# Scaling rows of the normalised adjacency built from per-node columns, with the first two node products interleaved into the preparation of B

A Trainium2 kernel in raw Bass, reviewed for correctness before it was run.

## The reference

~~~python
import numpy as np
import jax
import jax.numpy as jnp
def _softmax(x, axis=-1):
    return jax.nn.softmax(x, axis=axis)
def _gelu(x):
    return jax.nn.gelu(x, approximate=True)
def _silu(x):
    return jax.nn.silu(x)
def _sigmoid(x):
    return jax.nn.sigmoid(x)
def _layernorm(x, axis=-1, eps=1e-05):
    m = jnp.mean(x, axis=axis, keepdims=True)
    v = jnp.var(x, axis=axis, keepdims=True)
    return (x - m) / jnp.sqrt(v + eps)
def _scatter_add(tgt, idx, src, axis=0):
    return tgt.at[idx].add(src)
def _segment_sum(src, seg, n):
    return jax.ops.segment_sum(src, seg, n)
kernel_name = 'mk_adj_preln_d1_adj_r2_1bcdfb'
def setup_inputs(seed: int=0):
    np.random.seed(seed)
    _w = jnp.asarray
    def _rec_inputs():
        import jax
        import jax.numpy as jnp
        _gk = jax.random.key(seed)
        x = 7.22e-05 + 1 * jax.random.normal(jax.random.fold_in(_gk, 1), (64, 128, 1024), jnp.float32)
        _a = jax.random.bernoulli(jax.random.fold_in(_gk, 2), 0.015625, (128, 128))
        _a = jnp.logical_or(_a, jnp.swapaxes(_a, -1, -2))
        _a = jnp.logical_or(_a, jnp.eye(128, dtype=bool))
        _af = _a.astype(jnp.float32)
        _af = _af * jax.random.uniform(jax.random.fold_in(_gk, 3), (128, 128), jnp.float32, 0.05, 0.27663)
        adj = _af
        return (x, adj)
    x, adj = _rec_inputs()
    def _L0_gnn_setup():
        import jax, jax.numpy as jnp
        import numpy as np
        N, B, T = (1024, 16, 128)
        key = jax.random.key(seed)
        k1, k2, k3, k4 = jax.random.split(key, 4)
        x = jax.random.normal(k1, (B, T, N), dtype=jnp.float32)
        weight = jax.random.normal(k2, (T, T), dtype=jnp.float32) * (1.0 / np.sqrt(T))
        bias = jax.random.normal(k3, (T,), dtype=jnp.float32) * 0.01
        u = jax.random.uniform(k4, (N * N, 2), dtype=jnp.float32, minval=1e-06, maxval=1.0 - 1e-06)
        gumbel = -jnp.log(-jnp.log(u))
        return {'x': x, 'weight': weight, 'bias': bias, 'gumbel': gumbel}
    _L0_gnn_all = _L0_gnn_setup()
    _L0_gnn_in = {k: v for k, v in _L0_gnn_all.items() if k in ('bias', 'gumbel')}
    del _L0_gnn_all
    return {'x': x, 'adj': adj, 'L0_gnn_bias': _L0_gnn_in['bias'], 'L0_gnn_gumbel': _L0_gnn_in['gumbel']}
def reference(x, adj, L0_gnn_bias, L0_gnn_gumbel):
    import jax
    import jax.numpy as jnp
    def _L0_gnn_ref(x, weight, bias, gumbel):
        import jax, jax.numpy as jnp
        import numpy as np
        N, B, T = (1024, 16, 128)
        xp = jnp.transpose(x, (2, 0, 1))
        n = xp.shape[0]
        xs = jax.lax.stop_gradient(xp)
        x_avg = xs.mean(axis=1)
        x_norm = x_avg / jnp.maximum(jnp.linalg.norm(x_avg, axis=-1, keepdims=True), 1e-12)
        sim = (x_norm @ x_norm.T + 1.0) * 0.5
        sim_flat = sim.reshape(-1)
        score0 = sim_flat + gumbel[:, 0]
        score1 = 1.0 - sim_flat + gumbel[:, 1]
        adj = (score0 > score1).astype(xp.dtype).reshape(n, n)
        adj_sym = jnp.clip(adj + adj.T, 0.0, 1.0)
        nmask = jnp.clip(adj_sym + jnp.eye(n, dtype=xp.dtype), 0.0, 1.0)
        common = nmask @ nmask.T
        max_common = common.max()
        valid = adj_sym * (common > 1.0).astype(xp.dtype) > 0
        struct = jnp.where(valid, common / max_common * common, 0.0)
        W = adj * struct
        deg = W.sum(axis=0)
        dinv = jnp.where(deg > 0, deg ** (-0.5), 0.0)
        Wn = dinv[:, None] * W * dinv[None, :]
        xw = jnp.einsum('nbt,to->nbo', xp, weight)
        out = jnp.einsum('sd,sbt->dbt', Wn, xw) + bias
        return jnp.transpose(out, (1, 2, 0))
    h = jnp.maximum(_layernorm(x, axis=-1), 0.0)
    x = x + _L0_gnn_ref(h, adj, L0_gnn_bias, L0_gnn_gumbel)
    return x
_drawn_inputs = setup_inputs
def setup_inputs(seed=0):
    import zlib
    import numpy as np
    out = dict(_drawn_inputs(seed))
    spreads = {}
    factors = {'L0_gnn_bias': 6.086, 'L0_gnn_gumbel': 8.0}
    for name, (base, spread) in spreads.items():
        noise = np.random.default_rng([zlib.crc32(name.encode()), seed]).standard_normal(out[name].shape)
        drawn = base * np.exp(spread * noise) if base else spread * noise
        out[name] = jnp.asarray(drawn.astype(out[name].dtype))
    for name, factor in factors.items():
        out[name] = (out[name] * factor).astype(out[name].dtype)
    return out
~~~

## The kernel before

This version passed the check below.

Parts that the change does not touch are left out, as marked.

~~~python
from contextlib import ExitStack
import concourse.bass as bass
from concourse import mybir
def bass_preln_graph_layer(
    nc: bass.Bass,
    x: bass.AP,
    adj: bass.AP,
    bias: bass.AP,
    gumbel: bass.AP,
    out: bass.AP,
):
    fp32 = mybir.dt.float32
    fp16 = mybir.dt.float16
    int32 = mybir.dt.int32
    ALU = mybir.AluOpType
    ACT = mybir.ActivationFunctionType
    AX = mybir.AxisListType
    B, T, N = x.shape
    P = 128
    NB = N // P
    HALF = 512
    GROUPS = B // 4
    STREAMED = 3
    G_RING = 6
    LN_EPS = 1e-5
    NORM_EPS = 1e-12
    W_TOP = 2.0 ** 9
    H_UP = 2.0 ** 10
    B_UP = 2.0 ** 12
    C_DOWN = 1.0 / 8
    A_ONE = C_DOWN ** 2
    TINY = 1e-18
    EXPONENT = 0x7F800000
# ... lines 34 to 37 left out
    with ctx:
        def sb(name, shape, dt=fp32):
            return ctx.enter_context(nc.sbuf_tensor(name, shape, dt))
        def sem(name):
            return ctx.enter_context(nc.semaphore(name))
# ... lines 43 to 61 left out
               xring_f[:, 2 * N:4 * N], nm_f[:, 0:2 * N]]
        sim_h = [region_a[:, s, :] for s in (0, 1)]
        one_m = [region_a[:, s, :] for s in (2, 3)]
        score0 = [region_a[:, s, :] for s in (4, 5)]
        score1 = [region_a[:, s, :] for s in (6, 7)]
        x_sum = xring[:, 4, :]
        x_nrm = xring[:, 5, :]
        x_sq = xring[:, 6, :]
        diag_n = xring[:, 7, :]
        xw_uf = xw_u[:, :, :, :].rearrange("p k a n -> p (k a n)").bitcast(fp32)
        a_hi = adj_m
        a_lo = goutf.bitcast(fp16).rearrange("p (a n) -> p a n", n=N)
        h32_first = [xw_uf[:, N:2 * N], xw_uf[:, 2 * N:3 * N], rs_row[:, :]]
        h32_later = [region_a[:, k, :] for k in range(STREAMED)]
        h16 = [hring[:, k, :].bitcast(fp16).rearrange("p (a n) -> p a n", n=N) for k in range(STREAMED)]
        c_row = gout[:, 0, :]
        diag_d = gout[:, 1, :]
        s_row = gout[:, 2, :]
        pow_row = gout[:, 2, :]
        dinv_b = gout[:, 3, 0:HALF].bitcast(fp16).rearrange("p (a n) -> p a n", n=P)
        w_in = gout[:, 3, 0:P]
        w_t = gout[:, 3, P:2 * P]
        w_s = sb("w_s", [P, P])
        w16 = sb("w16", [P, 2, P], fp16)
        ones16 = sb("ones16", [P, 2], fp16)
        ident = sb("ident", [P, P])
        ident16 = sb("ident16", [P, P], fp16)
        ones = sb("ones", [P, P])
        bias_c = sb("bias_c", [P, 1])
        l1 = sb("l1", [P, 1])
        w_pow = sb("w_pow", [P, 1])
        w_up = sb("w_up", [P, 1])
        w_back = sb("w_back", [P, 1])
        stats = sb("stats", [P, 2, 4, 2, 6])
        mv = sb("mv", [P, 2, 4, 2])
        ve4 = sb("ve4", [P, 2, 4])
        sd = sb("sd", [P, 2, 4])
        y0 = sb("y0", [P, 2, 4])
        nt = sb("nt", [P, 2, 4])
        rstd = sb("rstd", [P, 2, 4])
        nmr = sb("nmr", [P, 2, 4])
        threes = sb("threes", [P, 4])
        zeros = sb("zeros", [P, 4])
        wait_pad = sb("wait_pad", [P, 1])
        col_v = sb("col_v", [P, NB])
        col_s = sb("col_s", [P, NB])
        col_y = sb("col_y", [P, NB])
        col_t = sb("col_t", [P, NB])
        rnorm = sb("rnorm", [P, NB])
        dinv = sb("dinv", [P, NB])
        dinv_up = sb("dinv_up", [P, NB])
        psum = ctx.enter_context(nc.psum_tensor("psum", [P, 8 * HALF], fp32))
        big = [psum[:, 0:N], psum[:, N:2 * N]]
        xwp = [psum[:, 2 * N:3 * N], psum[:, 3 * N:4 * N]]
        sum_ps = big[0]
        wt_ps = big[1][:, 0:P]
        ws_ps = big[1][:, HALF:HALF + P]
        norm_ps = big[1][:, 0:NB]
        deg_ps = xwp[0][:, 0:NB]
        sym_ps = big + xwp
        consts = sem("consts")
        w_loaded = sem("w_loaded")
        bias_loaded = sem("bias_loaded")
        w_turned = sem("w_turned")
        w_scaled = sem("w_scaled")
        w_back_turned = sem("w_back_turned")
        w_ready = sem("w_ready")
        x_loaded = [sem(f"x_loaded{s}") for s in range(16)]
        g_loaded = [sem(f"g_loaded{s}") for s in range(G_RING)]
        dve_step = sem("dve_step")
        pool_step = sem("pool_step")
        stats_made = sem("stats_made")
        mv_made = sem("mv_made")
        ve_made = sem("ve_made")
        sd_made = sem("sd_made")
# ... lines 137 to 158 left out
        sym_done = sem("sym_done")
        nm_even = sem("nm_even")
        nm_odd = sem("nm_odd")
        common_done = sem("common_done")
        sq_common = sem("sq_common")
        more_than_one = sem("more_than_one")
        a_made = sem("a_made")
        deg_done = sem("deg_done")
        degv_made = sem("degv_made")
        degs_made = sem("degs_made")
        dinv_made = sem("dinv_made")
        s_done = sem("s_done")
        ahi_made = sem("ahi_made")
        alo_pool = sem("alo_pool")
        alo_dve = sem("alo_dve")
        dinvb_made = sem("dinvb_made")
        diagd_made = sem("diagd_made")
        drow_done = sem("drow_done")
        srow_made = sem("srow_made")
        crow_made = sem("crow_made")
        rrow_made = sem("rrow_made")
        b_made = sem("b_made")
        bhi_made = sem("bhi_made")
        blo_dve = sem("blo_dve")
        blo_pool = sem("blo_pool")
        p_stats = sem("p_stats")
        p_mv = sem("p_mv")
        p_ve = sem("p_ve")
        p_sd = sem("p_sd")
        p_y0 = sem("p_y0")
        p_rstd = sem("p_rstd")
        p_h = sem("p_h")
        p_hlo = sem("p_hlo")
        p_xw = sem("p_xw")
        p_hi = sem("p_hi")
# ... lines 194 to 198 left out
        block = ctx.enter_context(nc.Block())
        def cached_xw(g, part):
            at = (g * 2 + part) * N
            return cache[:, bass.ds(at, N)]
        @block.sync
        def _(sp):
# ... lines 205 to 211 left out
            for s in range(2, 16):
                load_x(s, s // 4, s % 4)
            sp.dma_start(bias_c[:, :], bias.rearrange("(p a) -> p a", a=1)).then_inc(bias_loaded, 16)
            with sp.Fori(1, GROUPS // 4) as it:
                for s in range(16):
# ... lines 217 to 249 left out
        def _(pool):
            step = [0]
            def link(ins):
                step[0] += 1
                ins.then_inc(pool_step, 1)
                pool.wait_ge(pool_step, step[0])
            link(nc.gpsimd.memset(ident[:, :], 0.0))
            link(nc.gpsimd.affine_select(out=ident[:, :], in_=ident[:, :], compare_op=ALU.not_equal, fill=1.0,
                                         base=0, pattern=[[-1, P]], channel_multiplier=1))
            nc.gpsimd.tensor_copy(ident16[:, :], ident[:, :]).then_inc(consts, 1)
            link(nc.gpsimd.memset(ones16[:, :], 1.0))
            nc.gpsimd.memset(ones[:, :], 1.0).then_inc(consts, 1)
            link(nc.gpsimd.memset(threes[:, :], 3.0))
            link(nc.gpsimd.memset(zeros[:, :], 0.0))
            nc.gpsimd.memset(pool_sum, 0.0).then_inc(pool_added, 1)
            def newton(q, kk, y_ready, count, signal, base):
                pool.wait_ge(y_ready, count)
                y, v, t, r, m = y0[:, q, 0:kk], ve4[:, q, 0:kk], nt[:, q, 0:kk], rstd[:, q, 0:kk], nmr[:, q, 0:kk]
                nc.gpsimd.tensor_tensor(t, y, y, ALU.mult).then_inc(pool_step, 1)
                pool.wait_ge(pool_step, base + 1)
                nc.gpsimd.tensor_tensor(t, t, v, ALU.mult).then_inc(pool_step, 1)
                pool.wait_ge(pool_step, base + 2)
                nc.gpsimd.tensor_tensor(t, threes[:, 0:kk], t, ALU.subtract).then_inc(pool_step, 1)
                pool.wait_ge(pool_step, base + 3)
                nc.gpsimd.tensor_tensor(r, y, t, ALU.mult).then_inc(pool_step, 1)
                pool.wait_ge(pool_step, base + 4)
                nc.gpsimd.tensor_tensor(m, mv[:, q, 0:kk, 0], r, ALU.mult).then_inc(pool_step, 1)
                pool.wait_ge(pool_step, base + 5)
                nc.gpsimd.tensor_tensor(m, zeros[:, 0:kk], m, ALU.subtract).then_inc(signal, 1)
            base1 = step[0]
            def add(it, u, k):
                pool.wait_ge(h_made, it * 16 + (4 * u + k + 1))
                pool.wait_ge(pool_added, it * 8 + (2 * u + k + 1))
                nc.gpsimd.tensor_tensor(pool_sum, pool_sum, h1[(4 * u + k) % 8], ALU.add).then_inc(pool_added, 1)
            def pass1(it, first):
                for u in range(4):
                    newton(u % 2, 4, y0_made, it * 4 + (u + 1), rstd_made, it * 20 + (base1 + 5 * u))
# ... lines 287 to 292 left out
            add(GROUPS // 4 - 1, 3, 1)
            for i in range(NB):
                pool.wait_ge(onem_made, i + 1)
                pool.wait_ge(g_loaded[i % G_RING], 16 * (i // G_RING + 1))
                if i >= 2:
                    pool.wait_ge(adj_made, i - 1)
                nc.gpsimd.tensor_tensor(score1[i % 2], one_m[i % 2], gum[i % G_RING][:, 1:2 * N:2],
                                        ALU.add).then_inc(score1_made, 1)
            base2 = base1 + 5 * GROUPS
            newton(0, STREAMED, p_y0, 1, p_rstd, base2)
            for i in range(NB - 1):
                pool.wait_ge(ahi_made, i + 1)
                nc.gpsimd.tensor_tensor(a_lo[:, i, :], a_m[:, i, :], a_hi[:, i, :],
                                        ALU.subtract).then_inc(alo_pool, 1)
            pool.wait_ge(deg_done, 1)
            pool.wait_ge(dinv_made, 1)
            for j in range(NB):
                last = nc.gpsimd.tensor_tensor(diag_d[:, j * P:(j + 1) * P], ident[:, :],
                                               dinv[:, j:j + 1].to_broadcast([P, P]), ALU.mult)
            last.then_inc(diagd_made, 1)
            for i in range(0, NB, 2):
                pool.wait_ge(bhi_made, i + 1)
                nc.gpsimd.tensor_tensor(b_lo[:, i, :], a_m[:, i, :], b_hi[:, i, :],
                                        ALU.subtract).then_inc(blo_pool, 1)
            with pool.Fori(1, GROUPS) as g:
                newton(0, STREAMED, p_y0, g + 1, p_rstd, g * 5 + base2)
        @block.scalar
        def _(act):
            def normalise(x_tile, h_tile, q, k, signal):
                ins = nc.scalar.activation(h_tile, x_tile, ACT.Relu, bias=nmr[:, q, k:k + 1],
                                           scale=rstd[:, q, k:k + 1])
                if signal is not None:
                    ins.then_inc(signal, 1)
            def root(q, kk, signal):
                nc.scalar.activation(sd[:, q, 0:kk], ve4[:, q, 0:kk], ACT.Sqrt).then_inc(signal, 1)
            def hi_cached(g, u):
                act.wait_ge(xw_done, g + 1)
                nc.scalar.activation(cached_xw(g, 0), xwp[u], ACT.Copy).then_inc(hi_made, 1)
            act.wait_ge(ve_made, 1)
            root(0, 4, sd_made)
            def pass1(it, first, last):
                for u in range(4):
                    g = it * 4 + u
                    act.wait_ge(rstd_made, g + 1)
                    for k in range(4):
                        if not (first and u < 2):
                            if k < 2:
                                act.wait_ge(pool_added, g * 2 + (k - 2))
                            else:
                                act.wait_ge(h_used if k == 2 else xw_done, g * 2 - 3 if k == 2 else g - 1)
                        normalise(x1[4 * u + k], h1[(4 * u + k) % 8], u % 2, k, h_made)
                    if not (last and u == 3):
                        act.wait_ge(ve_made, g + 2)
                        root((u + 1) % 2, 4, sd_made)
                    if not (first and u == 0):
# ... lines 348 to 351 left out
            pass1(GROUPS // 4 - 1, False, True)
            act.wait_ge(xsum_made, 1)
            nc.scalar.activation(x_sq, x_sum, ACT.Square).then_inc(sq_made, 1)
            hi_cached(GROUPS - 1, 1)
            act.wait_ge(normv_made, 1)
            nc.scalar.activation(col_s[:, :], col_v[:, :], ACT.Sqrt).then_inc(norms_made, 1)
            for i in range(NB):
                act.wait_ge(sim_done, i + 1)
                if i >= 2:
                    act.wait_ge(score0_made, i - 1)
                nc.scalar.activation(sim_h[i % 2], big[i % 2], ACT.Copy, scale=0.5, bias=0.5).then_inc(simh_made, 1)
                act.wait_ge(simh_made, i + 1)
                if i >= 2:
                    act.wait_ge(score1_made, i - 1)
                nc.scalar.activation(one_m[i % 2], sim_h[i % 2], ACT.Copy, scale=-1.0, bias=1.0).then_inc(onem_made, 1)
            for i in range(0, NB, 2):
                act.wait_ge(sym_done, i + 1)
                nc.scalar.activation(nm_m[:, i, :], sym_ps[i % 4], ACT.Sign).then_inc(nm_even, 1)
            def normalise_streamed(x_tile, h32, k):
                normalise(x_tile, h32, 0, k, None)
                normalise(x_tile, h16[k][:, 0, :], 0, k, p_h)
            def high_a(i):
                act.wait_ge(a_made, i + 1)
                nc.scalar.activation(a_hi[:, i, :], a_m[:, i, :], ACT.Copy).then_inc(ahi_made, 1)
            for i in range(NB):
                act.wait_ge(common_done, i + 1)
                nc.scalar.activation(a_m[:, i, :], big[i % 2], ACT.Square, scale=C_DOWN).then_inc(sq_common, 1)
                if i == 0:
                    act.wait_ge(p_ve, 1)
                    root(0, STREAMED, p_sd)
                if i >= 1:
                    high_a(i - 1)
                    k = (i - 1) // 2
                    if i == 1:
                        act.wait_ge(p_rstd, 1)
                    if i % 2 == 1 and k < STREAMED:
                        normalise(x1[k], h32_first[k], 0, k, None)
                    elif k < STREAMED:
                        normalise(x1[k], h16[k][:, 0, :], 0, k, p_h)
            high_a(NB - 1)
            def hi_streamed(n, k, src=xwp[1]):
                act.wait_ge(p_xw, n + 1)
                nc.scalar.activation(xw_u[:, k, 0, :], src, ACT.Copy, scale=1.0 / H_UP).then_inc(p_hi, 1)
            hi_streamed(0, 0)
            act.wait_ge(degv_made, 1)
            nc.scalar.activation(col_s[:, :], col_v[:, :], ACT.Sqrt).then_inc(degs_made, 1)
            act.wait_ge(s_done, 1)
            nc.scalar.activation(s_row, big[0], ACT.Copy, bias=1e-20).then_inc(srow_made, 1)
            for i in range(NB):
                act.wait_ge(b_made, i + 1)
                nc.scalar.activation(b_hi[:, i, :], a_m[:, i, :], ACT.Copy).then_inc(bhi_made, 1)
            hi_streamed(1, 1, xwp[0])
            hi_streamed(2, 2)
            def pass2(it, us):
                for u in us:
                    g = it * 2 + u
                    act.wait_ge(p_ve, g + 2)
                    root(0, STREAMED, p_sd)
                    act.wait_ge(p_rstd, g + 2)
                    for k in range(STREAMED):
                        act.wait_ge(p_xw, g * 3 + (k + 1))
                        normalise_streamed(x1[4 * ((u + 1) % 2) + k], h32_later[k], k)
                    for k in range(STREAMED):
                        act.wait_ge(main_done, g * 4 + (k + 1))
                        hi_streamed(g * 3 + (k + 3), k)
            with act.Fori(0, GROUPS // 2 - 1) as it:
                pass2(it, (0, 1))
            pass2(GROUPS // 2 - 1, (0,))
        @block.vector
        def _(dve):
            step = [0]
            def link(ins):
                step[0] += 1
                ins.then_inc(dve_step, 1)
                dve.wait_ge(dve_step, step[0])
            def moments(x_tile, q, k, signal):
                nc.vector.bn_stats(stats[:, q, k, 0, :], x_tile[:, 0:HALF])
                nc.vector.bn_stats(stats[:, q, k, 1, :], x_tile[:, HALF:N]).then_inc(signal, 1)
            def variance(q, kk, up, stats_sem, n_stats, mv_sem, n_mv, ve_sem):
                dve.wait_ge(stats_sem, n_stats)
                nc.vector.memset(wait_pad[:, :], 0.0)
                for k in range(kk):
                    last = nc.vector.bn_aggr(mv[:, q, k, :], stats[:, q, k, :, :])
                last.then_inc(mv_sem, 1)
                dve.wait_ge(mv_sem, n_mv)
                nc.vector.tensor_scalar(ve4[:, q, 0:kk], mv[:, q, 0:kk, 1], LN_EPS, 4.0 / up ** 2, ALU.add,
                                        ALU.mult).then_inc(ve_sem, 1)
            def lo_cached(g, u):
                dve.wait_ge(hi_made, g + 1)
                nc.vector.tensor_tensor(cached_xw(g, 1), xwp[u], cached_xw(g, 0), ALU.subtract).then_inc(lo_made, 1)
            def tile_moments(it, u, k):
                dve.wait_ge(x_loaded[4 * u + k], it * 16 + 16)
# ... lines 444 to 454 left out
            link(nc.vector.tensor_scalar(w_back[:, :], w_pow[:, :], 1.0 / W_TOP, None, ALU.mult))
            nc.vector.tensor_scalar(w_t, wt_ps, w_up[:, 0:1], None, ALU.mult).then_inc(w_scaled, 1)
            dve.wait_ge(w_back_turned, 1)
            link(nc.vector.tensor_copy(w_s[:, :], ws_ps))
            link(nc.vector.tensor_copy(w16[:, 0, :], w_s[:, :]))
            nc.vector.tensor_tensor(w16[:, 1, :], w_s[:, :], w16[:, 0, :], ALU.subtract).then_inc(w_ready, 1)
            def pass1(it, first, last):
                for u in range(4):
                    g = it * 4 + u
# ... lines 464 to 496 left out
            for j in range(NB):
                last = nc.vector.tensor_scalar(diag_n[:, j * P:(j + 1) * P], ident[:, :], rnorm[:, j:j + 1], None,
                                               ALU.mult)
            last.then_inc(diagn_made, 1)
            lo_cached(GROUPS - 2, 0)
            lo_cached(GROUPS - 1, 1)
            dve.wait_ge(rnrow_done, 1)
            dve.wait_ge(xsum_made, 1)
            nc.vector.tensor_tensor(x_nrm, x_sum, big[1], ALU.mult).then_inc(xnrm_made, 1)
            def make_score0(i):
                dve.wait_ge(simh_made, i + 1)
# ... lines 508 to 519 left out
            for i in range(1, NB, 2):
                dve.wait_ge(sym_done, i + 1)
                nc.vector.tensor_scalar(nm_m[:, i, :], sym_ps[i % 4], 1.0, None, ALU.min).then_inc(nm_odd, 1)
            LOADS1 = 16 * (GROUPS // 4)
            def streamed_moments(q, nth, k, signal):
# ... lines 525 to 532 left out
            for i in range(NB):
                dve.wait_ge(sq_common, i + 1)
                nc.vector.scalar_tensor_tensor(out=a_m[:, i, :], in0=a_m[:, i, :], scalar=A_ONE, in1=a_m[:, i, :],
                                               op0=ALU.is_gt, op1=ALU.mult).then_inc(more_than_one, 1)
                dve.wait_ge(more_than_one, i + 1)
                nc.vector.tensor_tensor(a_m[:, i, :], a_m[:, i, :], adj_m[:, i, :], ALU.mult).then_inc(a_made, 1)
                if i == 0:
                    dve.wait_ge(p_sd, 1)
                    nc.vector.reciprocal(y0[:, 0, 0:STREAMED], sd[:, 0, 0:STREAMED]).then_inc(p_y0, 1)
                if i >= 2 and i % 2 == 0:
                    low_h(i // 2 - 1, h32_first[i // 2 - 1], i // 2 - 1)
            dve.wait_ge(ahi_made, NB)
            nc.vector.tensor_tensor(a_lo[:, NB - 1, :], a_m[:, NB - 1, :], a_hi[:, NB - 1, :],
                                    ALU.subtract).then_inc(alo_dve, 1)
            dve.wait_ge(deg_done, 1)
            nc.vector.tensor_copy(col_v[:, :], deg_ps).then_inc(degv_made, 1)
            dve.wait_ge(degs_made, 1)
            link(nc.vector.tensor_scalar(col_y[:, :], col_s[:, :], TINY, None, ALU.max))
            link(nc.vector.reciprocal(dinv[:, :], col_y[:, :]))
            dve.wait_ge(degv_made, 1)
            refine(col_v[:, :], dinv[:, :])
            nc.vector.scalar_tensor_tensor(out=dinv[:, :], in0=col_v[:, :], scalar=0.0, in1=dinv[:, :],
                                           op0=ALU.is_gt, op1=ALU.mult).then_inc(dinv_made, 1)
            def lo_streamed(n, k, src=xwp[1]):
                dve.wait_ge(p_hi, n + 1)
                nc.vector.scalar_tensor_tensor(out=xw_u[:, k, 1, :], in0=src, scalar=1.0 / H_UP,
                                               in1=xw_u[:, k, 0, :], op0=ALU.mult, op1=ALU.subtract).then_inc(p_lo, 1)
            dve.wait_ge(dinv_made, 1)
            dve.wait_ge(deg_done, 1)
            for i in range(NB):
                nc.vector.tensor_scalar(dinv_b[:, i, :], ones[:, :], dinv[:, i:i + 1], None,
                                        ALU.mult).then_inc(dinvb_made, 1)
            link(nc.vector.tensor_scalar(dinv_up[:, :], dinv[:, :], B_UP, None, ALU.mult))
            lo_streamed(0, 0)
            def prepare(u, nth, g):
                for k in range(STREAMED):
                    streamed_moments((u + 1) % 2, nth, k, p_stats)
                variance(0, STREAMED, H_UP, p_stats, g * 3 + 6, p_mv, g + 2, p_ve)
            prepare(0, 0, 0)
            dve.wait_ge(srow_made, 1)
            nc.vector.tensor_scalar(c_row.bitcast(int32), s_row.bitcast(int32), -1, EXPONENT, ALU.bitwise_xor,
                                    ALU.bitwise_and).then_inc(crow_made, 1)
            dve.wait_ge(crow_made, 1)
            def scale_block(i):
                nc.vector.scalar_tensor_tensor(out=a_m[:, i, :], in0=a_m[:, i, :], scalar=dinv_up[:, i:i + 1], in1=c_row,
                                               op0=ALU.mult, op1=ALU.mult).then_inc(b_made, 1)
            scale_block(0)
            for i in range(1, NB, 2):
                scale_block(i)
                if i + 1 < NB:
                    scale_block(i + 1)
                dve.wait_ge(bhi_made, i + 1)
                nc.vector.tensor_tensor(b_lo[:, i, :], a_m[:, i, :], b_hi[:, i, :],
                                        ALU.subtract).then_inc(blo_dve, 1)
            link(nc.vector.tensor_scalar(pow_row.bitcast(int32), s_row.bitcast(int32), EXPONENT, None,
                                         ALU.bitwise_and))
            dve.wait_ge(drow_done, 1)
            nc.vector.scalar_tensor_tensor(out=rs_row[:, :], in0=pow_row, scalar=0.5 / B_UP, in1=big[1],
                                           op0=ALU.mult, op1=ALU.mult).then_inc(rrow_made, 1)
            lo_streamed(1, 1, xwp[0])
            lo_streamed(2, 2)
            dve.wait_ge(bias_loaded, 16)
            dve.wait_ge(rrow_made, 1)
            def finish(it, s, first):
                g, k = it * 2 + s // 4, s % 4
                dve.wait_ge(main_done, g * 4 + (k + 1))
                if not (first and s < 4):
                    dve.wait_ge(out_stored[k], g * 16)
                nc.vector.scalar_tensor_tensor(out=gout[:, k, :], in0=big[k % 2], scalar=w_back[:, 0:1],
                                               in1=rs_row[:, :], op0=ALU.mult, op1=ALU.mult).then_inc(scaled, 1)
                dve.wait_ge(x_loaded[s], it * 16 + (LOADS1 + 16))
                dve.wait_ge(scaled, g * 4 + (k + 1))
                nc.vector.scalar_tensor_tensor(out=gout[:, k, :], in0=gout[:, k, :], scalar=bias_c[:, 0:1],
                                               in1=x1[s], op0=ALU.add, op1=ALU.add).then_inc(out_made, 1)
            def pass2(it, first, last):
                for u in range(2):
                    g = it * 2 + u
                    more = not (last and u == 1)
                    if more:
                        if not (first and u == 0):
                            prepare(u, it if u == 0 else it + 1, g)
                        dve.wait_ge(p_sd, g + 2)
                        nc.vector.reciprocal(y0[:, 0, 0:STREAMED], sd[:, 0, 0:STREAMED]).then_inc(p_y0, 1)
                    for k in range(4):
                        finish(it, 4 * u + k, first)
# ... lines 618 to 627 left out
        def _(pe):
            pe.wait_ge(consts, 2)
            pe.wait_ge(w_loaded, 16)
            nc.tensor.transpose(wt_ps, w_in, ident[:, :]).then_inc(w_turned, 1)
            pe.wait_ge(w_scaled, 1)
            nc.tensor.transpose(ws_ps, w_t, ident[:, :]).then_inc(w_back_turned, 1)
            pe.wait_ge(w_ready, 1)
            def make_xw(dst, h_tile, signal):
                for j in range(NB):
                    mm = nc.tensor.matmul(dst[:, j * P:(j + 1) * P], h_tile[:, j * P:(j + 1) * P], w_s[:, :],
                                          start=True, stop=True)
                mm.then_inc(signal, 1)
            def pass1(it, first, last):
                for u in range(4):
                    g = it * 4 + u
                    for k in (2, 3):
                        h_tile = h1[(4 * u + k) % 8]
                        pe.wait_ge(h_made, g * 4 + (k + 1))
                        for c in range(0, N, HALF):
                            mm = nc.tensor.matmul(sum_ps[:, c:c + HALF], ident[:, :], h_tile[:, c:c + HALF],
                                                  start=(first and u == 0 and k == 2),
                                                  stop=(last and u == 3 and k == 3), skip_group_check=True)
                        mm.then_inc(h_used, 1)
                    if not (first and u < 2):
                        pe.wait_ge(lo_made, g - 1)
                    make_xw(xwp[u % 2], h_tile, xw_done)
            pass1(0, True, False)
# ... lines 655 to 664 left out
            for j in range(NB):
                mm = nc.tensor.matmul(norm_ps[:, j:j + 1], x_sq[:, j * P:(j + 1) * P], ones[:, 0:1],
                                      start=True, stop=True)
            mm.then_inc(norm_done, 1)
            spread(big[1], diag_n, diagn_made, rnrow_done)
            pe.wait_ge(xnrm_made, 1)
            for i in range(NB):
                if i >= 2:
                    pe.wait_ge(simh_made, i - 1)
                for c in range(0, N, HALF):
                    mm = nc.tensor.matmul(big[i % 2][:, c:c + HALF], x_nrm[:, i * P:(i + 1) * P],
                                          x_nrm[:, c:c + HALF], start=True, stop=True)
                mm.then_inc(sim_done, 1)
            pe.wait_ge(adj_made, NB)
            pe.wait_ge(simh_made, NB)
            pe.wait_ge(lo_made, GROUPS)
            for i in range(NB):
                if i >= 4:
                    pe.wait_ge(nm_odd if i % 2 else nm_even, i // 2 - 1)
                dst = sym_ps[i % 4]
                for c in range(0, N, HALF):
# ... lines 686 to 690 left out
                nc.tensor.matmul(dst[:, i * P:(i + 1) * P], ident16[:, :], ident16[:, :],
                                 start=False, stop=True, skip_group_check=True).then_inc(sym_done, 1)
            def degree(i):
                pe.wait_ge(alo_pool if i < NB - 1 else alo_dve, i + 1 if i < NB - 1 else 1)
                for part in (a_hi, a_lo):
                    for j in range(NB):
# ... lines 697 to 699 left out
                return mm
            pe.wait_ge(nm_even, 3)
            for i in range(NB):
                if i >= 2:
                    pe.wait_ge(sq_common, i - 1)
                for kb in range(NB):
                    if i == 0:
                        pe.wait_ge(nm_odd if kb % 2 else nm_even, kb // 2 + 1)
                    for c in range(0, N, HALF):
                        mm = nc.tensor.matmul(big[i % 2][:, c:c + HALF], nm_m[:, kb, i * P:(i + 1) * P],
                                              nm_m[:, kb, c:c + HALF], start=(kb == 0), stop=(kb == NB - 1))
                mm.then_inc(common_done, 1)
                if i >= 3:
                    degree(i - 3)
            def xw_streamed(n, k, n_out, dst=xwp[1]):
                pe.wait_ge(p_hlo, n + 1)
                if n_out is not None:
                    pe.wait_ge(p_lo, n_out)
                pairs = ((0, 0), (0, 1), (1, 0))
                for j in range(NB):
                    for a, b in pairs:
                        mm = nc.tensor.matmul(dst[:, j * P:(j + 1) * P], h16[k][:, a, j * P:(j + 1) * P],
                                              w16[:, b, :], start=((a, b) == pairs[0]), stop=((a, b) == pairs[-1]))
                mm.then_inc(p_xw, 1)
            degree(NB - 3)
            xw_streamed(0, 0, None)
            degree(NB - 2)
            degree(NB - 1).then_inc(deg_done, 1)
            pe.wait_ge(sq_common, NB)
            for i in range(NB):
                pe.wait_ge(dinvb_made, i + 1)
                for c in range(0, N, HALF):
                    mm = nc.tensor.matmul(big[0][:, c:c + HALF], dinv_b[:, i, :], a_hi[:, i, c:c + HALF],
                                          start=(i == 0), stop=(i == NB - 1))
            mm.then_inc(s_done, 1)
            xw_streamed(1, 1, None, xwp[0])
            spread(big[1], diag_d, diagd_made, drow_done)
            xw_streamed(2, 2, 1)
            def node_product(g, k, hi, lo, first):
                dst = big[k % 2]
                for j in range(NB):
                    if first:
                        pe.wait_ge(bhi_made, j + 1)
                        pe.wait_ge(blo_dve if j % 2 else blo_pool, j // 2 + 1)
                    for xw, parts in ((hi, (b_hi, b_lo)), (lo, (b_hi,))):
                        for part in parts:
                            for c in range(0, N, HALF):
                                mm = nc.tensor.matmul(dst[:, c:c + HALF], xw[:, j * P:(j + 1) * P],
                                                      part[:, j, c:c + HALF],
                                                      start=(j == 0 and xw is hi and part is b_hi),
                                                      stop=(j == NB - 1 and xw is lo))
                mm.then_inc(main_done, 1)
            def pass2(it, first, last):
                for u in range(2):
                    g = it * 2 + u
                    for k in range(4):
                        opening = first and u == 0
                        if opening and k < 2:
                            pe.wait_ge(rrow_made if k else srow_made, 1)
                        else:
                            pe.wait_ge(scaled, g * 4 + (k - 1))
                        if k < STREAMED:
                            pe.wait_ge(p_lo, g * 3 + (k + 1))
                            node_product(g, k, xw_u[:, k, 0, :], xw_u[:, k, 1, :], opening and k == 0)
                        else:
                            node_product(g, k, cached_xw(g, 0), cached_xw(g, 1), False)
                        if k >= 1 and not (last and u == 1):
                            xw_streamed(g * 3 + (k + 2), k - 1, g * 3 + (k + 2))
            pass2(0, True, False)
            with pe.Fori(1, GROUPS // 2 - 1) as it:
                pass2(it, False, False)
            pass2(GROUPS // 2 - 1, False, True)
_INS = ['x', 'adj', 'L0_gnn_bias', 'L0_gnn_gumbel']
_OUTS = [((64, 128, 1024), 'float32')]
def kernel(**inputs):
    import numpy as _np
    import concourse.bacc as _bacc
    from concourse import mybir as _mybir
    from concourse.bass_utils import run_bass_kernel_spmd as _run
    nc = _bacc.Bacc("TRN2", target_bir_lowering=False, num_devices=1)
    arrays, args = {}, []
    for name in _INS:
        a = _np.ascontiguousarray(inputs[name])
        arrays[f"in_{name}_dram"] = a
        args.append(nc.dram_tensor(f"in_{name}_dram", a.shape, _mybir.dt.from_np(a.dtype), kind="ExternalInput").ap())
    for i, (shape, dtype) in enumerate(_OUTS):
        dt = _mybir.dt.from_np(_np.dtype(dtype))
        args.append(nc.dram_tensor(f"out_{i}_dram", shape, dt, kind="ExternalOutput").ap())
# ... lines 788 to 792 left out
~~~

## The change

The column sums that choose each node's power-of-two scale are computed as a `[P, NB]` column by thin matmuls, where a full broadcast row was computed before. Scale and back-scale are derived on those small columns. They are broadcast across partitions by a bf16 ones-by-diagonal product (`c_ps`) and an fp32 `spread` (`r_ps`), both in `xwp[0]`. The second streamed tile is projected earlier, and the first two tiles' `b_hi` products start as soon as each block of `b_hi` exists; the `b_lo` products follow, so TensorE waits less.

~~~diff
--- before.py
+++ after.py
@@ -10,8 +10,9 @@
     out: bass.AP,
 ):
     fp32 = mybir.dt.float32
     fp16 = mybir.dt.float16
+    bf16 = mybir.dt.bfloat16
     int32 = mybir.dt.int32
     ALU = mybir.AluOpType
     ACT = mybir.ActivationFunctionType
     AX = mybir.AxisListType
@@ -73,13 +74,11 @@
         a_lo = goutf.bitcast(fp16).rearrange("p (a n) -> p a n", n=N)
         h32_first = [xw_uf[:, N:2 * N], xw_uf[:, 2 * N:3 * N], rs_row[:, :]]
         h32_later = [region_a[:, k, :] for k in range(STREAMED)]
         h16 = [hring[:, k, :].bitcast(fp16).rearrange("p (a n) -> p a n", n=N) for k in range(STREAMED)]
-        c_row = gout[:, 0, :]
-        diag_d = gout[:, 1, :]
-        s_row = gout[:, 2, :]
-        pow_row = gout[:, 2, :]
-        dinv_b = gout[:, 3, 0:HALF].bitcast(fp16).rearrange("p (a n) -> p a n", n=P)
+        diag_c = gout[:, 1, 0:HALF].bitcast(bf16)
+        diag_r = gout[:, 2, :]
+        ones_b = gout[:, 3, 0:P // 2].bitcast(bf16)
         w_in = gout[:, 3, 0:P]
         w_t = gout[:, 3, P:2 * P]
         w_s = sb("w_s", [P, P])
         w16 = sb("w16", [P, 2, P], fp16)
@@ -109,16 +108,23 @@
         col_t = sb("col_t", [P, NB])
         rnorm = sb("rnorm", [P, NB])
         dinv = sb("dinv", [P, NB])
         dinv_up = sb("dinv_up", [P, NB])
+        dinv16 = sb("dinv16", [P, NB], fp16)
+        s_col = sb("s_col", [P, NB])
+        c_col = sb("c_col", [P, NB])
+        r_col = sb("r_col", [P, NB])
         psum = ctx.enter_context(nc.psum_tensor("psum", [P, 8 * HALF], fp32))
         big = [psum[:, 0:N], psum[:, N:2 * N]]
         xwp = [psum[:, 2 * N:3 * N], psum[:, 3 * N:4 * N]]
         sum_ps = big[0]
         wt_ps = big[1][:, 0:P]
         ws_ps = big[1][:, HALF:HALF + P]
         norm_ps = big[1][:, 0:NB]
         deg_ps = xwp[0][:, 0:NB]
+        s_ps = xwp[0][:, HALF:HALF + NB]
+        c_ps = xwp[0]
+        r_ps = xwp[0]
         sym_ps = big + xwp
         consts = sem("consts")
         w_loaded = sem("w_loaded")
         bias_loaded = sem("bias_loaded")
@@ -170,13 +176,15 @@
         s_done = sem("s_done")
         ahi_made = sem("ahi_made")
         alo_pool = sem("alo_pool")
         alo_dve = sem("alo_dve")
-        dinvb_made = sem("dinvb_made")
-        diagd_made = sem("diagd_made")
-        drow_done = sem("drow_done")
-        srow_made = sem("srow_made")
-        crow_made = sem("crow_made")
+        dinv16_made = sem("dinv16_made")
+        onesb_made = sem("onesb_made")
+        diagc_made = sem("diagc_made")
+        crow_done = sem("crow_done")
+        rcol_made = sem("rcol_made")
+        diagr_made = sem("diagr_made")
+        rrow_done = sem("rrow_done")
         rrow_made = sem("rrow_made")
         b_made = sem("b_made")
         bhi_made = sem("bhi_made")
         blo_dve = sem("blo_dve")
@@ -304,13 +312,14 @@
                 pool.wait_ge(ahi_made, i + 1)
                 nc.gpsimd.tensor_tensor(a_lo[:, i, :], a_m[:, i, :], a_hi[:, i, :],
                                         ALU.subtract).then_inc(alo_pool, 1)
             pool.wait_ge(deg_done, 1)
-            pool.wait_ge(dinv_made, 1)
+            nc.gpsimd.memset(ones_b, 1.0).then_inc(onesb_made, 1)
+            pool.wait_ge(rcol_made, 1)
             for j in range(NB):
-                last = nc.gpsimd.tensor_tensor(diag_d[:, j * P:(j + 1) * P], ident[:, :],
-                                               dinv[:, j:j + 1].to_broadcast([P, P]), ALU.mult)
-            last.then_inc(diagd_made, 1)
+                last = nc.gpsimd.tensor_tensor(diag_r[:, j * P:(j + 1) * P], ident[:, :],
+                                               r_col[:, j:j + 1].to_broadcast([P, P]), ALU.mult)
+            last.then_inc(diagr_made, 1)
             for i in range(0, NB, 2):
                 pool.wait_ge(bhi_made, i + 1)
                 nc.gpsimd.tensor_tensor(b_lo[:, i, :], a_m[:, i, :], b_hi[:, i, :],
                                         ALU.subtract).then_inc(blo_pool, 1)
@@ -394,15 +403,15 @@
                 nc.scalar.activation(xw_u[:, k, 0, :], src, ACT.Copy, scale=1.0 / H_UP).then_inc(p_hi, 1)
             hi_streamed(0, 0)
             act.wait_ge(degv_made, 1)
             nc.scalar.activation(col_s[:, :], col_v[:, :], ACT.Sqrt).then_inc(degs_made, 1)
-            act.wait_ge(s_done, 1)
-            nc.scalar.activation(s_row, big[0], ACT.Copy, bias=1e-20).then_inc(srow_made, 1)
+            hi_streamed(1, 1, big[0])
+            hi_streamed(2, 2)
             for i in range(NB):
                 act.wait_ge(b_made, i + 1)
                 nc.scalar.activation(b_hi[:, i, :], a_m[:, i, :], ACT.Copy).then_inc(bhi_made, 1)
-            hi_streamed(1, 1, xwp[0])
-            hi_streamed(2, 2)
+            act.wait_ge(rrow_done, 1)
+            nc.scalar.activation(rs_row[:, :], r_ps, ACT.Copy).then_inc(rrow_made, 1)
             def pass2(it, us):
                 for u in us:
                     g = it * 2 + u
                     act.wait_ge(p_ve, g + 2)
@@ -557,40 +566,36 @@
                 dve.wait_ge(p_hi, n + 1)
                 nc.vector.scalar_tensor_tensor(out=xw_u[:, k, 1, :], in0=src, scalar=1.0 / H_UP,
                                                in1=xw_u[:, k, 0, :], op0=ALU.mult, op1=ALU.subtract).then_inc(p_lo, 1)
             dve.wait_ge(dinv_made, 1)
-            dve.wait_ge(deg_done, 1)
-            for i in range(NB):
-                nc.vector.tensor_scalar(dinv_b[:, i, :], ones[:, :], dinv[:, i:i + 1], None,
-                                        ALU.mult).then_inc(dinvb_made, 1)
+            nc.vector.tensor_copy(dinv16[:, :], dinv[:, :]).then_inc(dinv16_made, 1)
             link(nc.vector.tensor_scalar(dinv_up[:, :], dinv[:, :], B_UP, None, ALU.mult))
             lo_streamed(0, 0)
+            lo_streamed(1, 1, big[0])
             def prepare(u, nth, g):
                 for k in range(STREAMED):
                     streamed_moments((u + 1) % 2, nth, k, p_stats)
                 variance(0, STREAMED, H_UP, p_stats, g * 3 + 6, p_mv, g + 2, p_ve)
-            prepare(0, 0, 0)
-            dve.wait_ge(srow_made, 1)
-            nc.vector.tensor_scalar(c_row.bitcast(int32), s_row.bitcast(int32), -1, EXPONENT, ALU.bitwise_xor,
-                                    ALU.bitwise_and).then_inc(crow_made, 1)
-            dve.wait_ge(crow_made, 1)
-            def scale_block(i):
-                nc.vector.scalar_tensor_tensor(out=a_m[:, i, :], in0=a_m[:, i, :], scalar=dinv_up[:, i:i + 1], in1=c_row,
+            dve.wait_ge(s_done, 1)
+            link(nc.vector.tensor_scalar(s_col[:, :], s_ps, 1e-20, None, ALU.max))
+            link(nc.vector.tensor_scalar(c_col[:, :].bitcast(int32), s_col[:, :].bitcast(int32), -1, EXPONENT,
+                                         ALU.bitwise_xor, ALU.bitwise_and))
+            for j in range(NB):
+                nc.vector.tensor_scalar(diag_c[:, j * P:(j + 1) * P], ident[:, :], c_col[:, j:j + 1], None,
+                                        ALU.mult).then_inc(diagc_made, 1)
+            link(nc.vector.tensor_scalar(r_col[:, :].bitcast(int32), s_col[:, :].bitcast(int32), EXPONENT, None,
+                                         ALU.bitwise_and))
+            nc.vector.scalar_tensor_tensor(out=r_col[:, :], in0=r_col[:, :], scalar=0.5 / B_UP, in1=dinv[:, :],
+                                           op0=ALU.mult, op1=ALU.mult).then_inc(rcol_made, 1)
+            dve.wait_ge(crow_done, 1)
+            for i in range(NB):
+                nc.vector.scalar_tensor_tensor(out=a_m[:, i, :], in0=a_m[:, i, :], scalar=dinv_up[:, i:i + 1], in1=c_ps,
                                                op0=ALU.mult, op1=ALU.mult).then_inc(b_made, 1)
-            scale_block(0)
             for i in range(1, NB, 2):
-                scale_block(i)
-                if i + 1 < NB:
-                    scale_block(i + 1)
                 dve.wait_ge(bhi_made, i + 1)
                 nc.vector.tensor_tensor(b_lo[:, i, :], a_m[:, i, :], b_hi[:, i, :],
                                         ALU.subtract).then_inc(blo_dve, 1)
-            link(nc.vector.tensor_scalar(pow_row.bitcast(int32), s_row.bitcast(int32), EXPONENT, None,
-                                         ALU.bitwise_and))
-            dve.wait_ge(drow_done, 1)
-            nc.vector.scalar_tensor_tensor(out=rs_row[:, :], in0=pow_row, scalar=0.5 / B_UP, in1=big[1],
-                                           op0=ALU.mult, op1=ALU.mult).then_inc(rrow_made, 1)
-            lo_streamed(1, 1, xwp[0])
+            prepare(0, 0, 0)
             lo_streamed(2, 2)
             dve.wait_ge(bias_loaded, 16)
             dve.wait_ge(rrow_made, 1)
             def finish(it, s, first):
@@ -725,23 +730,42 @@
             xw_streamed(0, 0, None)
             degree(NB - 2)
             degree(NB - 1).then_inc(deg_done, 1)
             pe.wait_ge(sq_common, NB)
-            for i in range(NB):
-                pe.wait_ge(dinvb_made, i + 1)
-                for c in range(0, N, HALF):
-                    mm = nc.tensor.matmul(big[0][:, c:c + HALF], dinv_b[:, i, :], a_hi[:, i, c:c + HALF],
+            xw_streamed(1, 1, None, big[0])
+            pe.wait_ge(dinv16_made, 1)
+            for j in range(NB):
+                for i in range(NB):
+                    mm = nc.tensor.matmul(s_ps[:, j:j + 1], a_hi[:, i, j * P:(j + 1) * P], dinv16[:, i:i + 1],
                                           start=(i == 0), stop=(i == NB - 1))
             mm.then_inc(s_done, 1)
-            xw_streamed(1, 1, None, xwp[0])
-            spread(big[1], diag_d, diagd_made, drow_done)
             xw_streamed(2, 2, 1)
-            def node_product(g, k, hi, lo, first):
+            pe.wait_ge(onesb_made, 1)
+            for j in range(NB):
+                pe.wait_ge(diagc_made, j + 1)
+                mm = nc.tensor.matmul(c_ps[:, j * P:(j + 1) * P], ones_b, diag_c[:, j * P:(j + 1) * P],
+                                      start=True, stop=True)
+            mm.then_inc(crow_done, 1)
+            pe.wait_ge(p_lo, 2)
+            for j in range(NB):
+                pe.wait_ge(bhi_made, j + 1)
+                for k in (0, 1):
+                    for part in (0, 1):
+                        for c in range(0, N, HALF):
+                            nc.tensor.matmul(big[k][:, c:c + HALF], xw_u[:, k, part, j * P:(j + 1) * P],
+                                             b_hi[:, j, c:c + HALF], start=(j == 0 and part == 0), stop=False)
+            spread(r_ps, diag_r, diagr_made, rrow_done)
+            for k in (0, 1):
+                for j in range(NB):
+                    if k == 0:
+                        pe.wait_ge(blo_dve if j % 2 else blo_pool, j // 2 + 1)
+                    for c in range(0, N, HALF):
+                        mm = nc.tensor.matmul(big[k][:, c:c + HALF], xw_u[:, k, 0, j * P:(j + 1) * P],
+                                              b_lo[:, j, c:c + HALF], start=False, stop=(j == NB - 1))
+                mm.then_inc(main_done, 1)
+            def node_product(k, hi, lo):
                 dst = big[k % 2]
                 for j in range(NB):
-                    if first:
-                        pe.wait_ge(bhi_made, j + 1)
-                        pe.wait_ge(blo_dve if j % 2 else blo_pool, j // 2 + 1)
                     for xw, parts in ((hi, (b_hi, b_lo)), (lo, (b_hi,))):
                         for part in parts:
                             for c in range(0, N, HALF):
                                 mm = nc.tensor.matmul(dst[:, c:c + HALF], xw[:, j * P:(j + 1) * P],
@@ -752,18 +776,15 @@
             def pass2(it, first, last):
                 for u in range(2):
                     g = it * 2 + u
                     for k in range(4):
-                        opening = first and u == 0
-                        if opening and k < 2:
-                            pe.wait_ge(rrow_made if k else srow_made, 1)
-                        else:
+                        if not (first and u == 0 and k < 2):
                             pe.wait_ge(scaled, g * 4 + (k - 1))
-                        if k < STREAMED:
-                            pe.wait_ge(p_lo, g * 3 + (k + 1))
-                            node_product(g, k, xw_u[:, k, 0, :], xw_u[:, k, 1, :], opening and k == 0)
-                        else:
-                            node_product(g, k, cached_xw(g, 0), cached_xw(g, 1), False)
+                            if k < STREAMED:
+                                pe.wait_ge(p_lo, g * 3 + (k + 1))
+                                node_product(k, xw_u[:, k, 0, :], xw_u[:, k, 1, :])
+                            else:
+                                node_product(k, cached_xw(g, 0), cached_xw(g, 1))
                         if k >= 1 and not (last and u == 1):
                             xw_streamed(g * 3 + (k + 2), k - 1, g * 3 + (k + 2))
             pass2(0, True, False)
             with pe.Fori(1, GROUPS // 2 - 1) as it:
~~~

## The check

The check is the build for the chip, then a run in the instruction-level simulator with its race detector on. The run must end, and the outputs must be finite and agree with the reference within bounds. The ways it can end:

A. it passes
B. a data race: two accesses to the same memory (SBUF, PSUM or DRAM) that nothing orders, a PSUM bank conflict among them
C. a semaphore race: a wait that different increments can meet, or an increment or clear that is not ordered with a wait and can change what the wait sees
D. deadlock or hang: instructions wait on each other for ever, whether the build finds the cycle, the simulator stops, or the run times out
E. NaN or inf turns up in an output or on the way
F. wrong values: finite, but they differ from the reference by more than the check allows
G. a read of memory that was never written or still holds another tile's data, or an access out of bounds
H. the build refuses the kernel: no space, an operand or instruction that the hardware rules do not allow, or a check of the builder such as low-precision accumulation
I. the chip stops the program with an error

## The review, before the run

**PSUM banks 4 and 5 (`xwp[0]`).** They now carry four things in turn, so this is the riskiest area.
- `deg_ps` (bank 4) is read by VectorE before `degv_made`. TensorE's next write there is far behind `dinv16_made`.
- `s_ps` (bank 5) is written before `s_done`. It is read by the linked `tensor_scalar(s_col, s_ps, ...)`, and `c_ps` is written only after `diagc_made`, which VectorE raises after that link.
- `c_ps` is read by eight scale instructions, `b_made` 1 to 8. `spread(r_ps, ...)` follows the j loop, whose last wait is `bhi_made` 8. ScalarE raises that only after `b_made` 8, so every read of `c_ps` is finished.
- `r_ps` is read by ScalarE after `rrow_done`. Nothing later uses `xwp[0]`; pass 2 stays on `xwp[1]`.

**`big[0]` and `big[1]`.**
- `xw_streamed(1, 1, None, big[0])` follows `sq_common` NB.
- ScalarE reads `big[0]` (`p_hi` 2), then VectorE does (`p_lo` 2). The first product waits `pe.wait_ge(p_lo, 2)`.
- `big[1]` was last read under `sq_common` 8.
- The four open groups lie in four different banks. Each starts once, at `j == 0 and part == 0`, and stops at the last `b_lo` block.
- The `spread` in the middle clears written-bits only in banks 4 and 5.
- The terms are hi·b_hi, lo·b_hi and hi·b_lo, as in `node_product`.

**Thin sums.** Each column j of `s_ps` is a complete group before the next starts. A later start clears bits but keeps data, the same pattern as `norm_ps`. The orientation gives s for node j·128+p, matching `dinv`.

**SBUF reuse in `gout` (over `a_lo`).**
- `diag_c` covers `a_lo` 2, `diag_r` covers 4 and 5, and `ones_b` starts 6.
- Pool waits `deg_done`, and VectorE waits `deg_done` and `s_done`, before writing.
- `finish` overwrites these only after `main_done`, which follows TensorE's reads of all three.

**`xw_u` and `rs_row` over `h32_first`.** `hi_streamed(1, ...)` needs `p_xw` 2, which follows `p_hlo` 2, so the `low_h` reads are over. `rs_row` is rewritten after `p_hlo` 3 by the same chain.

**Counts.**
- `main_done` is 1 and 2 from the opening block. Pass 2 skips those products but still issues `xw_streamed(3, 0, 3)`, then waits `scaled` 1 for k = 2.
- `p_hi` and `p_lo` keep their order 1, 2, 3.
- `diagc_made` gets eight increments for eight waits.

**Deadlock.**
- ScalarE raises `degs_made` before blocking on `p_xw` 2 and 3.
- VectorE raises `dinv16_made` before blocking on `p_hi`.
- `rcol_made` precedes VectorE's wait on `crow_done`, so Pool can finish `diag_r`.
- `b_lo` on VectorE precedes `prepare`, and ScalarE reaches `rrow_made` without needing `p_ve`. No cycle was found.

**Pass-2 overwrites.** `h32_later` is written after `p_rstd` 2. That follows Pool's even `b_lo` work and, through `p_y0`, VectorE's odd blocks, so an alias with `a_m` would also be safe.

**Numerics.**
- c is a power of two, exact in bf16. With the 1e-20 clamp the exponent field is at least 60, so c is at most 2^68.
- 0.5·pow·c = 1 still holds, because both come from one `s_col`.
- `dinv16` has the same fp16 rounding as the old `dinv_b`.
- r goes through an fp32 product, as `dinv` did.

**Legality.** Each VectorE instruction has at most one PSUM tensor. Pool touches no PSUM. The odd columns of `dinv16` start on a 2-byte boundary, which the Trainium skill's page on SBUF allows for a 2-byte dtype. The new tensors add about 128 bytes per partition, and semaphores grow by two.

**Least trust.** The chain `b_made` → `bhi_made` → `spread(r_ps, ...)` is the only thing that protects `c_ps`. It holds because j runs through the last block. A smaller residue is the code left out, such as the sync engine's waits and the body of `spread`.

Chances: A 87%, B 4%, C 1%, D 2%, E 1%, F 2%, G 1%, H 2%, I 0%.

Forecast: A

## The result

The version passed the check.

## Why

The check ended clean. No run with a part left out is shown, so each account of a slip below is read from the code and not run.

**Bank reuse in `xwp[0]`.** `c_ps` and `r_ps` are the same two banks.
- VectorE reads `c_ps` in all eight scale instructions, each signalling `b_made`. ScalarE raises `bhi_made` only after the matching `b_made`. TensorE waits `pe.wait_ge(bhi_made, j + 1)` up to 8 before it issues `spread(r_ps, diag_r, diagr_made, rrow_done)`.
- Had the spread been placed before that loop, only `diagr_made` would have been left to hold it. Pool can raise that while VectorE still reads `c_ps`, so the row could have been overwritten in use.
- `s_ps` is read under `link(...)` before VectorE makes `diag_c`. `c_ps` waits `diagc_made`, so that handover is closed too.

**Projection in `big[0]`.** `xw_streamed(1, 1, None, big[0])` now fills the banks in which the first node product later accumulates. `hi_streamed(1, 1, big[0])` and `lo_streamed(1, 1, big[0])` read them, and `pe.wait_ge(p_lo, 2)` stands before the product's first matmul. Without that wait VectorE's read would be guarded only through increments on its later work, such as `diagc_made`.

**The coupled move on ScalarE and VectorE.** VectorE now runs `lo_streamed(1, 1, big[0])`, which waits `p_hi` 2, ahead of the scale blocks. ScalarE therefore has to run `hi_streamed(1, 1, big[0])` before its `act.wait_ge(b_made, i + 1)` loop, and it does.
- Suppose ScalarE's `hi_streamed(1, ...)` and `hi_streamed(2, 2)` had both stayed after the loop, as in the version before. ScalarE, in the loop, would wait for `b_made` 1, whose instruction stands later in VectorE's stream.
- VectorE, standing earlier at `lo_streamed(1, ...)`, would wait for `p_hi` 2, which ScalarE would signal only after the loop. That is a deadlock.

**Split accumulation.** Four groups are open across the opening block: two 512-column halves for each of two tiles, one group per bank. Each starts once, under `start=(j == 0 and part == 0)`, and closes under `stop=(j == NB - 1)` in the `b_lo` pass. A start on `j == 0` alone would have restarted the group at `part == 1` and dropped the first `hi` term. Traffic between the two passes goes to `xwp[0]`, in other banks.

**Counts.** The opening block raises `main_done` twice. `if not (first and u == 0 and k < 2)` skips exactly those two products, while the following `xw_streamed` call stays outside the `if`. Had the call moved inside, `xw_streamed(3, 0, 3)` would be missing and `p_xw` would stay one short for the rest of pass 2.

**Numbers.** `c_col` and `r_col` both come from `s_col`, so 0.5·pow·c is 1. A power of two is exact in bf16, and each column of `diag_c` holds one non-zero value, so the ones product returns c unchanged. Clamping at 1e-20 keeps c at or below 2^68. `dinv16` rounds to fp16, as the old `dinv_b` did.

**Not settled.** The body of `spread`, the sync engine's waits and the layouts of `a_m`, `b_hi` and `b_lo` are among the lines left out. The output error margin and any gain in speed are not shown.

## On a chip

No run on a chip is shown. The Trainium skill's page on PSUM says that two engines in one bank × quadrant at once raise an error and that a wrongly cleared accumulation group gives wrong numbers silently. The waits and start flags above are meant to exclude both, but that rests on the code, and the accuracy of the fp32 product behind `r_ps` on silicon is not shown.

## The review in hindsight

The forecast was right. The deciding step was to treat `xwp[0]` as one place with four successive contents and to find the last reader before each new writer. For `c_ps` that led through `b_made` to `bhi_made` 8 and so to the `spread`. Counting `main_done` and `p_xw` across the skipped products closed the other likely fault.

There is one real gap. The deadlock list says that VectorE raises `dinv16_made` before blocking on `p_hi`, and that ScalarE raises `degs_made` before blocking on `p_xw` 2 and 3. It never sets VectorE's new wait on `p_hi` 2 against ScalarE's loop on `b_made`. That pair is safe only because `hi_streamed(1, 1, big[0])` moved ahead of the loop. "No cycle was found" is correct, but the move that prevents the nearest cycle is not named.

The statement that the `spread` clears bits only in banks 4 and 5 rests on its arguments, since its body is among the lines left out. The review did mark that as a residue.

## What to carry to other kernels

When a change gives one PSUM bank several successive uses, list the contents in order and, for each new writer, find the wait that stands after the last read of the old contents. When a step moves earlier on one engine, check that its partner step on the other engine moved ahead of every wait that depends on it. When an accumulation is split into two passes, check that each bank × quadrant is started once and that no other start touches it in between. The Trainium skill's page on PSUM says such a mistake gives wrong sums without an error.
